# A change to a kernel

A Trainium2 kernel in Tile. Each change is traced through the code before it is run; then its result is given, and at the end why.

## The inputs

The reference program's inputs, by name, type and shape:

~~~text
L0_attn_a_x: float32 [4, 1024, 256]
L0_attn_a_kernel: float32 [3, 16, 256, 64]
L0_attn_a_WO: float32 [1, 1024, 256]
L0_attn_b_w_down_q: float32 [128, 256]
L0_attn_b_w_down_kv: float32 [128, 256]
L0_attn_b_w_up_q: float32 [1024, 128]
L0_attn_b_w_up_k: float32 [1024, 128]
L0_attn_b_w_up_v: float32 [1024, 128]
L0_attn_b_w_out: float32 [256, 1024]
L0_attn_b_ln_scale: float32 [256]
L0_attn_b_ln_bias: float32 [256]
L0_ffn_w1: float32 [256, 1024]
L0_ffn_b1: float32 [1024]
L0_ffn_w2: float32 [1024, 256]
L0_ffn_b2: float32 [256]
~~~

## The kernel

This version passes the check below.

~~~python
from contextlib import ExitStack
import concourse.bass as bass
import concourse.tile as tile
from concourse import mybir
from concourse.bass import ts
from concourse.masks import make_identity
from concourse._compat import with_exitstack
F32 = mybir.dt.float32
AF = mybir.ActivationFunctionType
ALU = mybir.AluOpType
AX = mybir.AxisListType
PSUM = bass.MemoryType.PSUM
P = 128
B, S, D = 4, 1024, 256
H, DH = 16, 64
F = 1024
NC = D // P
NT = S // P
NF = F // P
QB = 512
NQB = S // QB
TQ = QB // P
SQ = 32
NG = P // SQ
HB = 2
NHB = NT // HB
LAG = 4
EPS = 1e-5
@with_exitstack
def hybrid_block_kernel(
    ctx: ExitStack,
    tc: tile.TileContext,
    x, wqkv_a, wo_a, wdq, wdkv, wuq, wuk, wuv, wo_b, ln_s, ln_b, w1, b1, w2, b2,
    rope_cos, rope_sin, out,
):
    nc = tc.nc
    ctx.enter_context(tc.manual_schedule())
    const = ctx.enter_context(tc.tile_pool(name="const", bufs=1))
    small = ctx.enter_context(tc.tile_pool(name="small", bufs=6))
    ps_sc = ctx.enter_context(tc.tile_pool(name="ps_sc", bufs=3, space=PSUM))
    ps_av = ctx.enter_context(tc.tile_pool(name="ps_av", bufs=1, space=PSUM))
    ps_mm = ctx.enter_context(tc.tile_pool(name="ps_mm", bufs=1, space=PSUM))
    xv = x.rearrange("(b t p) d -> b p t d", p=P, t=NT)
    ov = out.rearrange("(b t p) d -> b p t d", p=P, t=NT)
    xs = [const.tile([P, NT, D], F32, tag=f"x{b}", name=f"x{b}") for b in range(B)]
    for h in range(NQB):
        nc.sync.dma_start(xs[0][:, ts(h, TQ), :], xv[0, :, ts(h, TQ), :])
    ident = const.tile([P, P], F32, name="ident")
    make_identity(nc, ident)
    eps = const.tile([P, 1], F32, name="eps")
    nc.vector.memset(eps, EPS)
    b1_sb = const.tile([P, NF], F32, name="b1_sb")
    lns_sb = const.tile([P, NC], F32, name="lns_sb")
    lnb_sb = const.tile([P, NC], F32, name="lnb_sb")
    def load_rest():
        for b in range(1, B):
            nc.sync.dma_start(xs[b], xv[b])
        nc.gpsimd.dma_start(b1_sb, b1.rearrange("(c p) -> p c", p=P))
        nc.gpsimd.dma_start(lns_sb, ln_s.rearrange("(c p) -> p c", p=P))
        nc.gpsimd.dma_start(lnb_sb, ln_b.rearrange("(c p) -> p c", p=P))
    def row_stats(src, n):
        stats = small.tile([P, n, 6], F32, tag="stats", name="stats")
        mv = small.tile([P, n, 2], F32, tag="mv", name="mv")
        for t in range(n):
            nc.vector.bn_stats(stats[:, t, :], src[:, t, :])
            nc.vector.bn_aggr(mv[:, t, :], stats[:, t, :])
        return mv
    def inverse_std(mv, n):
        rstd = small.tile([P, n], F32, tag="rstd", name="rstd")
        nc.scalar.activation(rstd, mv[:, :, 1], AF.Sqrt, bias=eps)
        nc.vector.reciprocal(rstd, rstd)
        return rstd
    def normalize(dst, src, mv, rstd, n):
        for t in range(n):
            nc.vector.tensor_scalar(
                dst[:, t, :], src[:, t, :], mv[:, t, 0:1], rstd[:, t : t + 1],
                op0=ALU.subtract, op1=ALU.mult,
            )
    def transposed(dst, src, c, affine=None):
        tr = ps_mm.tile([P, TQ, P], F32, tag="mm", name="tr")
        for t in range(TQ):
            nc.tensor.transpose(tr[:, t, :], src[:, t, ts(c, P)], ident)
        trf = tr.rearrange("p t q -> p (t q)")
        if affine is None:
            nc.scalar.copy(dst[:, c, :], trf)
        else:
            nc.scalar.activation(
                dst[:, c, :], trf, AF.Identity,
                scale=affine[0][:, c : c + 1], bias=affine[1][:, c : c + 1],
            )
    def paired(out, parts):
        for i, (lhsT, rhs) in enumerate(parts):
            for j in range(2):
                nc.tensor.matmul(
                    out[ts(j, DH)], lhsT[:, ts(j, DH)], rhs,
                    start=(i == 0), stop=(i == len(parts) - 1),
                )
    def attention(prep_batch, prep_pair, wo_sb, stack):
        pool = lambda name, bufs: stack.enter_context(tc.tile_pool(name=name, bufs=bufs))
        pp, tp, ptp, otp, tmp = pool("p", 2), pool("T", 2), pool("pT", 2), pool("oT", 2), pool("tmp", 1)
        wp = pool("wide", 1)
        pairs = [(b, pr) for b in range(B) for pr in range(NF)]
        steps = [(g, qs) for g in range(len(pairs)) for qs in range(NT)]
        n = len(steps)
        before, after = {}, {}
        tiles = {}
        for g, (b, pr) in enumerate(pairs):
            if pr == 0:
                for k, f in prep_batch(b):
                    before.setdefault(NT * g - 3 * NT + k if g else -2, []).append(f)
            got, work = prep_pair(b, pr)
            tiles[g] = got
            for k, f in work:
                before.setdefault(NT * g - NT + k if g else -2, []).append(f)
        sc, probs, total, wide, T, pT, av, oT = {}, {}, {}, {}, {}, {}, {}, {}
        def scores(s):
            g, qs = steps[s]
            qT, kT = tiles[g]["qT"], tiles[g]["kT"]
            for j in range(2):
                sc[s, j] = ps_sc.tile([P, S], F32, tag="sc", name="sc")
            for m in range(S // 512):
                for j in range(2):
                    rows = slice(j * DH, (j + 1) * DH)
                    nc.tensor.matmul(
                        sc[s, j][:, ts(m, 512)], qT()[rows, ts(qs, P)], kT()[rows, ts(m, 512)],
                        start=True, stop=True,
                    )
        def exponentials(s):
            h, q = divmod(s, HB)
            if q == 0:
                total[h] = small.tile([P, HB, 2], F32, tag="total", name="total")
            p = probs[s] = pp.tile([P, 2, S], F32, tag="p", name="p")
            for j in range(2):
                nmax = small.tile([P, 1], F32, tag="nmax", name="nmax")
                nc.vector.tensor_reduce(nmax, sc[s, j], AX.X, ALU.max, negate=True)
                nc.scalar.activation(
                    p[:, j, :], sc.pop((s, j)), AF.Exp, bias=nmax,
                    accum_out=total[h][:, q, j : j + 1],
                )
        def turn(s):
            h, q = divmod(s, HB)
            if q == 0:
                T[h] = tp.tile([P, NG, HB, 2 * NT, SQ], F32, tag="T", name="T")
            nc.vector.transpose(
                T[h][:, :, q, :, :].rearrange("p c k i -> p k c i"),
                probs.pop(s).rearrange("p j (k c i) -> p (j k) c i", c=NG, i=SQ),
            )
            if q == HB - 1:
                pT[h] = ptp.tile([P, NG, HB, 2 * NT, SQ], F32, tag="pT", name="pT")
                for a in range(NG):
                    for c in range(NG):
                        nc.sync.dma_start(pT[h][ts(c, SQ), a], T[h][ts(a, SQ), c])
                T.pop(h)
                nc.vector.reciprocal(total[h], total[h])
        def weigh(h, part):
            g = HB * h // NT
            v = tiles[g]["v"]()
            if part == 0:
                t = total.pop(h)
                wide[h] = wp.tile([P, HB, 2, DH], F32, tag="wide", name="wide")
                nc.gpsimd.tensor_copy(wide[h], t.unsqueeze(3).to_broadcast([P, HB, 2, DH]))
                av[h] = ps_av.tile([P, 2, HB * P], F32, tag="av", name="av")
            for k in range(part * NT // 2, (part + 1) * NT // 2):
                for j in range(2):
                    nc.tensor.matmul(
                        av[h][ts(j, DH), 0, :], v[:, k, ts(j, DH)], pT[h][:, :, :, j * NT + k, :],
                        start=(k == 0), stop=(k == NT - 1),
                    )
            if part == 1:
                for q in range(HB):
                    paired(av[h][:, 1, ts(q, P)], [(wide[h][:, q].rearrange("p j d -> p (j d)"), ident)])
                wide.pop(h)
                both = tmp.tile([P, 2, HB * P], F32, tag="both", name="both")
                nc.scalar.copy(both, av.pop(h))
                oT[h] = otp.tile([P, HB * P], F32, tag="oT", name="oT")
                nc.gpsimd.tensor_tensor(
                    oT[h].rearrange("p (q a i) -> p a q i", a=NG, i=SQ),
                    both[:, 0].rearrange("p (a q i) -> p a q i", a=NG, i=SQ),
                    both[:, 1].rearrange("p (q a i) -> p a q i", a=NG, i=SQ),
                    op=ALU.mult,
                )
                pT.pop(h)
        def project(h):
            g, t0 = divmod(HB * h, NT)
            b, pr = pairs[g]
            po = ps_mm.tile([P, HB, D], F32, tag="mm", name="po")
            for t in range(HB):
                paired(po[:, t, :], [(oT[h][:, ts(t, P)], wo_sb[:, pr, :])])
            oT.pop(h)
            got = tmp.tile([P, HB, D], F32, tag="tmp", name="got")
            nc.scalar.copy(got, po)
            xd = xs[b][:, t0 : t0 + HB, :]
            nc.gpsimd.tensor_add(xd, xd, got)
        for s in range(-2, n + LAG + 3):
            for f in before.get(s, ()):
                f()
            if 0 <= s + 1 < n:
                scores(s + 1)
            if 0 <= s + 1 < n:
                exponentials(s + 1)
            if 0 <= s < n:
                turn(s)
            h, part = divmod(s - LAG, HB)
            if 0 <= h < n // HB:
                weigh(h, part)
            if part == 0 and 0 <= h - 1 < n // HB:
                project(h - 1)
    def ffn(store):
        with tc.tile_pool(name="fw", bufs=1) as fw, tc.tile_pool(name="fx", bufs=2) as fx, \
                tc.tile_pool(name="fh", bufs=2) as fh, tc.tile_pool(name="fg", bufs=2) as fg:
            w1_sb = fw.tile([P, NC, F], F32, name="w1_sb")
            w2_sb = fw.tile([P, NF, D], F32, name="w2_sb")
            b2_sb = fw.tile([P, D], F32, name="b2_sb")
            nc.gpsimd.dma_start(b2_sb, b2.partition_broadcast(P))
            nc.gpsimd.dma_start(w1_sb, w1.rearrange("(c p) f -> p c f", p=P))
            nc.gpsimd.dma_start(w2_sb, w2.rearrange("(c p) d -> p c d", p=P))
            def normed(b, qb):
                xb = xs[b][:, ts(qb, TQ), :]
                mv = row_stats(xb, TQ)
                rstd = inverse_std(mv, TQ)
                xn = fx.tile([P, TQ, D], F32, tag="xn", name="xn")
                normalize(xn, xb, mv, rstd, TQ)
                for t in range(TQ):
                    nc.gpsimd.tensor_add(xb[:, t, :], xb[:, t, :], b2_sb)
                hT = fh.tile([P, NC, QB], F32, tag="hT", name="hT")
                for c in range(NC):
                    transposed(hT, xn, c)
                return hT
            blocks = [(b, qb) for b in range(B) for qb in range(NQB)]
            hT = normed(*blocks[0])
            for n, (b, qb) in enumerate(blocks):
                gT = fg.tile([P, NF, QB], F32, tag="gT", name="gT")
                for f in range(NF):
                    ph = ps_sc.tile([P, QB], F32, tag="sc", name="ph")
                    for c in range(NC):
                        nc.tensor.matmul(
                            ph, w1_sb[:, c, ts(f, P)], hT[:, c, :],
                            start=(c == 0), stop=(c == NC - 1),
                        )
                    nc.scalar.activation(gT[:, f, :], ph, AF.Gelu, bias=b1_sb[:, f : f + 1])
                if n + 1 < len(blocks):
                    hT = normed(*blocks[n + 1])
                for t2 in range(TQ // 2):
                    po = ps_av.tile([P, 2, D], F32, tag="av", name="po")
                    for t in range(2):
                        for f in range(NF):
                            nc.tensor.matmul(
                                po[:, t, :], gT[:, f, ts(2 * t2 + t, P)], w2_sb[:, f, :],
                                start=(f == 0), stop=(f == NF - 1),
                            )
                    t0 = qb * TQ + 2 * t2
                    xd = xs[b][:, t0 : t0 + 2, :]
                    nc.vector.tensor_add(xd, xd, po)
                if store:
                    nc.sync.dma_start(ov[b, :, ts(qb, TQ), :], xs[b][:, ts(qb, TQ), :])
    with ExitStack() as st:
        pool = lambda name, bufs: st.enter_context(tc.tile_pool(name=name, bufs=bufs))
        wa, hp, xp, qkp, vp = pool("wa", 1), pool("ha", 2), pool("xa", 1), pool("qk", 2), pool("v", 2)
        wqkv_sb = wa.tile([P, 3, NC, F], F32, name="wqkv_sb")
        wo_sb = wa.tile([P, NF, D], F32, name="wo_sb")
        for i in (1, 0, 2):
            nc.gpsimd.dma_start(wqkv_sb[:, i], wqkv_a[i].rearrange("(c p) f -> p c f", p=P))
        nc.gpsimd.dma_start(wo_sb, wo_a.rearrange("(c p) d -> p c d", p=P))
        load_rest()
        scale_a = 1.0 / (DH * DH * H)
        hTs = {}
        def batch_a(b):
            work = []
            for qb in range(NQB):
                xb = xs[b][:, ts(qb, TQ), :]
                k = {}
                def first(xb=xb, k=k):
                    k["mv"] = row_stats(xb, TQ)
                def second(k=k):
                    k["rstd"] = inverse_std(k["mv"], TQ)
                def third(xb=xb, k=k):
                    k["xn"] = xp.tile([P, TQ, D], F32, tag="xn", name="xn")
                    normalize(k["xn"], xb, k["mv"], k["rstd"], TQ)
                def turned(c, k=k, qb=qb):
                    if c == 0:
                        hTs[b, qb] = hp.tile([P, NC, QB], F32, tag=f"hT{qb}", name=f"hT{qb}")
                    transposed(hTs[b, qb], k["xn"], c)
                work += [(8 * qb, first), (8 * qb + 1, second), (8 * qb + 2, third)]
                work += [(8 * qb + 4 + c, lambda c=c, f=turned: f(c)) for c in range(NC)]
            return work
        def pair_a(b, pr):
            made = {}
            def qk(i, qb):
                name = ("qT", "kT")[i]
                if qb == 0:
                    made[name] = qkp.tile([P, S], F32, tag=name, name=name)
                pq = ps_mm.tile([P, QB], F32, tag="mm", name="pq")
                paired(pq, [(wqkv_sb[:, i, c, ts(pr, P)], hTs[b, qb][:, c, :]) for c in range(NC)])
                dst = made[name][:, ts(qb, QB)]
                if i == 0:
                    nc.scalar.mul(dst, pq, scale_a)
                else:
                    nc.scalar.copy(dst, pq)
            def values(qb):
                if qb == 0:
                    made["v"] = vp.tile([P, NT, P], F32, tag="v", name="v")
                pv = ps_mm.tile([P, TQ, P], F32, tag="mm", name="pv")
                for t in range(TQ):
                    paired(pv[:, t, :], [
                        (hTs[b, qb][:, c, ts(t, P)], wqkv_sb[:, 2, c, ts(pr, P)]) for c in range(NC)
                    ])
                nc.scalar.copy(made["v"][:, ts(qb, TQ), :], pv)
            work = [(2 * (1 - i) + qb, lambda i=i, qb=qb: qk(i, qb)) for i in (1, 0) for qb in range(NQB)]
            work += [(4 + qb, lambda qb=qb: values(qb)) for qb in range(NQB)]
            return {name: lambda name=name: made[name] for name in ("qT", "kT", "v")}, work
        attention(batch_a, pair_a, wo_sb, st)
    ffn(store=False)
    with ExitStack() as st:
        pool = lambda name, bufs: st.enter_context(tc.tile_pool(name=name, bufs=bufs))
        wb, hp, xp, rp = pool("wb", 1), pool("hb", 2), pool("xb", 1), pool("rope", 2)
        cp, qkp, vp = pool("cb", 1), pool("qk", 2), pool("v", 2)
        wd_sb = wb.tile([P, 2, NC, P], F32, name="wd_sb")
        wu_sb = wb.tile([P, 3, F], F32, name="wu_sb")
        wsw_sb = wb.tile([P, 2, F], F32, name="wsw_sb")
        wo_sb = wb.tile([P, NF, D], F32, name="wo_sb")
        cos_sb = wb.tile([P, S], F32, name="cos_sb")
        sin_sb = wb.tile([P, S], F32, name="sin_sb")
        for i, w in enumerate((wdq, wdkv)):
            nc.sync.dma_start(wd_sb[:, i], w.rearrange("(c p) r -> p c r", p=P))
        for i, w in enumerate((wuq, wuk, wuv)):
            nc.sync.dma_start(wu_sb[:, i, :], w)
        for j in range(2):
            nc.sync.dma_start(cos_sb[j * DH : (j + 1) * DH, :], rope_cos)
            nc.sync.dma_start(sin_sb[j * DH : (j + 1) * DH, :], rope_sin)
        nc.sync.dma_start(wo_sb, wo_b.rearrange("(c p) d -> p c d", p=P))
        for i in range(2):
            src = wu_sb[:, i, :].rearrange("p (n two) -> p n two", two=2)
            dst = wsw_sb[:, i, :].rearrange("p (n two) -> p n two", two=2)
            nc.gpsimd.tensor_copy(dst[:, :, 0], src[:, :, 1])
            nc.gpsimd.tensor_copy(dst[:, :, 1], src[:, :, 0])
        scale_b = 1.0 / 8.0
        cs = {}
        def batch_b(b):
            work = []
            for qb in range(NQB):
                xb = xs[b][:, ts(qb, TQ), :]
                k = {}
                def first(xb=xb, k=k):
                    mv = row_stats(xb, TQ)
                    k["mv"], k["rstd"] = mv, inverse_std(mv, TQ)
                def second(xb=xb, k=k):
                    x1 = k["x1"] = xp.tile([P, TQ, D], F32, tag="x1", name="x1")
                    normalize(x1, xb, k["mv"], k["rstd"], TQ)
                    nc.gpsimd.tensor_add(xb, xb, x1)
                def third(k=k):
                    mv = row_stats(k["x1"], TQ)
                    k["mv"], k["rstd"] = mv, inverse_std(mv, TQ)
                def fourth(k=k):
                    normalize(k["x1"], k["x1"], k["mv"], k["rstd"], TQ)
                def turned(c, k=k):
                    if c == 0:
                        k["hT"] = hp.tile([P, NC, QB], F32, tag="hT", name="hT")
                    transposed(k["hT"], k["x1"], c, affine=(lns_sb, lnb_sb))
                def down(i, k=k, qb=qb):
                    if qb == 0:
                        cs[b, i] = cp.tile([P, S], F32, tag=f"c{i}", name=f"c{i}")
                    pc = ps_mm.tile([P, QB], F32, tag="mm", name="pc")
                    paired(pc, [(wd_sb[:, i, c, :], k["hT"][:, c, :]) for c in range(NC)])
                    nc.scalar.copy(cs[b, i][:, ts(qb, QB)], pc)
                work += [(8 * qb + m, f) for m, f in enumerate((first, second, third, fourth))]
                work += [(8 * qb + 4 + c, lambda c=c, f=turned: f(c)) for c in range(NC)]
                work += [(2 * NT + 1 - i, lambda i=i, f=down: f(i)) for i in range(2)]
            return work
        def pair_b(b, pr):
            made = {}
            def qk(i, m):
                name = ("qT", "kT")[i]
                if m == 0:
                    made[name] = qkp.tile([P, S], F32, tag=name, name=name)
                cols = ts(m, QB // 2)
                pq = ps_mm.tile([P, 2, QB // 2], F32, tag="mm", name="pq")
                for r, w in enumerate((wu_sb, wsw_sb)):
                    paired(pq[:, r, :], [(w[:, i, ts(pr, P)], cs[b, i][:, cols])])
                dst = made[name][:, cols]
                t2 = rp.tile([P, 2, QB // 2], F32, tag="t2", name="t2")
                nc.scalar.mul(t2, pq, (scale_b, 1.0)[i])
                nc.gpsimd.tensor_mul(dst, t2[:, 0, :], cos_sb[:, cols])
                nc.gpsimd.tensor_mul(t2[:, 1, :], t2[:, 1, :], sin_sb[:, cols])
                nc.gpsimd.tensor_add(dst, dst, t2[:, 1, :])
            def values(qb):
                if qb == 0:
                    made["v"] = vp.tile([P, NT, P], F32, tag="v", name="v")
                pv = ps_mm.tile([P, TQ, P], F32, tag="mm", name="pv")
                for t in range(TQ):
                    paired(pv[:, t, :], [(cs[b, 1][:, ts(qb * TQ + t, P)], wu_sb[:, 2, ts(pr, P)])])
                nc.scalar.copy(made["v"][:, ts(qb, TQ), :], pv)
            work = [(m + 4 * (1 - i), lambda i=i, m=m: qk(i, m)) for i in (1, 0) for m in range(2 * NQB)]
            work += [(4 + 2 * qb, lambda qb=qb: values(qb)) for qb in range(NQB)]
            return {name: lambda name=name: made[name] for name in ("qT", "kT", "v")}, work
        attention(batch_b, pair_b, wo_sb, st)
    ffn(store=True)
def _rope_tables():
    import numpy as np
    base = 10000.0
    inv_freq = 1.0 / base ** (np.arange(0, DH, 2, dtype=np.float32) / DH)
    freqs = np.outer(np.arange(S, dtype=np.float32), inv_freq)
    cos = np.concatenate([np.cos(freqs), np.cos(freqs)], -1)[:, ::2]
    sin = np.concatenate([np.sin(freqs), np.sin(freqs)], -1)[:, ::2]
    cos = np.repeat(cos.T, 2, axis=0)
    sin = np.repeat(sin.T, 2, axis=0)
    sin[0::2] *= -1.0
    return cos.astype(np.float32), sin.astype(np.float32)
def kernel(**inputs):
    import numpy as np
    import concourse.bacc as bacc
    from concourse.bass_utils import run_bass_kernel_spmd
    given = {k: np.asarray(v) for k, v in inputs.items()}
    a, b, f = "L0_attn_a_", "L0_attn_b_", "L0_ffn_"
    cos, sin = _rope_tables()
    laid = {
        "x": given[a + "x"].reshape(B * S, D),
        "wqkv_a": given[a + "kernel"].transpose(0, 2, 1, 3).reshape(3, D, F),
        "wo_a": given[a + "WO"][0].reshape(DH, H, D).transpose(1, 0, 2).reshape(F, D),
        "wdq": given[b + "w_down_q"].T,
        "wdkv": given[b + "w_down_kv"].T,
        "wuq": given[b + "w_up_q"].T,
        "wuk": given[b + "w_up_k"].T,
        "wuv": given[b + "w_up_v"].T,
        "wo_b": given[b + "w_out"].T,
        "ln_s": given[b + "ln_scale"],
        "ln_b": given[b + "ln_bias"],
        "w1": given[f + "w1"],
        "b1": given[f + "b1"],
        "w2": given[f + "w2"],
        "b2": given[f + "b2"],
        "rope_cos": cos,
        "rope_sin": sin,
    }
    nc = bacc.Bacc("TRN2", target_bir_lowering=False, num_devices=1)
    arrays, args = {}, []
    for name, v in laid.items():
        arrays[f"in_{name}"] = v = np.ascontiguousarray(v)
        args.append(
            nc.dram_tensor(f"in_{name}", v.shape, mybir.dt.from_np(v.dtype), kind="ExternalInput").ap()
        )
    args.append(nc.dram_tensor("out_0", (B * S, D), F32, kind="ExternalOutput").ap())
    with tile.TileContext(nc) as tc:
        hybrid_block_kernel(tc, *args)
    r = run_bass_kernel_spmd(nc, [arrays], core_ids=[0])
    return r.results[0]["out_0"].reshape(B, S, D)
~~~

## The check

Each version is built for the chip and then run in the instruction-level simulator with its race detector on. The run must end, and the outputs must be finite and agree with the reference within bounds. A version can fail by a data race, a semaphore race, a deadlock, NaN or inf, wrong values, a read of memory that it has not written, or a refusal by the build. The simulator fills memory that was never written with NaN and refuses most reads of bytes that still belong to an earlier tile. Tile gives a tile its slot at its first write; tiles of one tag take their slots in the order in which the code first writes them, while other ready work may be reordered; a deadlock over slots is found when the kernel is built.

## Change 1, to the kernel above

~~~diff
--- before.py
+++ after.py
@@ -24,7 +24,7 @@
 NG = P // SQ
 HB = 2
 NHB = NT // HB
-LAG = 4
+LAG = 5
 EPS = 1e-5
 @with_exitstack
 def hybrid_block_kernel(
@@ -38,8 +38,7 @@
     const = ctx.enter_context(tc.tile_pool(name="const", bufs=1))
     small = ctx.enter_context(tc.tile_pool(name="small", bufs=6))
     ps_sc = ctx.enter_context(tc.tile_pool(name="ps_sc", bufs=3, space=PSUM))
-    ps_av = ctx.enter_context(tc.tile_pool(name="ps_av", bufs=1, space=PSUM))
-    ps_mm = ctx.enter_context(tc.tile_pool(name="ps_mm", bufs=1, space=PSUM))
+    ps_mm = ctx.enter_context(tc.tile_pool(name="ps_mm", bufs=2, space=PSUM))
     xv = x.rearrange("(b t p) d -> b p t d", p=P, t=NT)
     ov = out.rearrange("(b t p) d -> b p t d", p=P, t=NT)
     xs = [const.tile([P, NT, D], F32, tag=f"x{b}", name=f"x{b}") for b in range(B)]
@@ -92,7 +91,7 @@
         for i, (lhsT, rhs) in enumerate(parts):
             for j in range(2):
                 nc.tensor.matmul(
-                    out[ts(j, DH)], lhsT[:, ts(j, DH)], rhs,
+                    out[ts(j, DH)], lhsT[:, ts(j, DH)], rhs[j],
                     start=(i == 0), stop=(i == len(parts) - 1),
                 )
     def attention(prep_batch, prep_pair, wo_sb, stack):
@@ -102,17 +101,18 @@
         pairs = [(b, pr) for b in range(B) for pr in range(NF)]
         steps = [(g, qs) for g in range(len(pairs)) for qs in range(NT)]
         n = len(steps)
-        before, after = {}, {}
+        pieces = {}
         tiles = {}
         for g, (b, pr) in enumerate(pairs):
             if pr == 0:
-                for k, f in prep_batch(b):
-                    before.setdefault(NT * g - 3 * NT + k if g else -2, []).append(f)
-            got, work = prep_pair(b, pr)
-            tiles[g] = got
-            for k, f in work:
-                before.setdefault(NT * g - NT + k if g else -2, []).append(f)
-        sc, probs, total, wide, T, pT, av, oT = {}, {}, {}, {}, {}, {}, {}, {}
+                for k, place, f in prep_batch(b):
+                    at = (NT * g - 3 * NT + k, place) if g else (-2, 0)
+                    pieces.setdefault(at, []).append(f)
+            tiles[g], work = prep_pair(b, pr)
+            for k, place, f in work:
+                at = (NT * g - NT + k, place) if g else (-2, 0)
+                pieces.setdefault(at, []).append(f)
+        sc, probs, total, T, pT, oT = {}, {}, {}, {}, {}, {}
         def scores(s):
             g, qs = steps[s]
             qT, kT = tiles[g]["qT"], tiles[g]["kT"]
@@ -152,59 +152,54 @@
                         nc.sync.dma_start(pT[h][ts(c, SQ), a], T[h][ts(a, SQ), c])
                 T.pop(h)
                 nc.vector.reciprocal(total[h], total[h])
-        def weigh(h, part):
-            g = HB * h // NT
-            v = tiles[g]["v"]()
-            if part == 0:
-                t = total.pop(h)
-                wide[h] = wp.tile([P, HB, 2, DH], F32, tag="wide", name="wide")
-                nc.gpsimd.tensor_copy(wide[h], t.unsqueeze(3).to_broadcast([P, HB, 2, DH]))
-                av[h] = ps_av.tile([P, 2, HB * P], F32, tag="av", name="av")
-            for k in range(part * NT // 2, (part + 1) * NT // 2):
-                for j in range(2):
-                    nc.tensor.matmul(
-                        av[h][ts(j, DH), 0, :], v[:, k, ts(j, DH)], pT[h][:, :, :, j * NT + k, :],
-                        start=(k == 0), stop=(k == NT - 1),
-                    )
-            if part == 1:
-                for q in range(HB):
-                    paired(av[h][:, 1, ts(q, P)], [(wide[h][:, q].rearrange("p j d -> p (j d)"), ident)])
-                wide.pop(h)
-                both = tmp.tile([P, 2, HB * P], F32, tag="both", name="both")
-                nc.scalar.copy(both, av.pop(h))
-                oT[h] = otp.tile([P, HB * P], F32, tag="oT", name="oT")
-                nc.gpsimd.tensor_tensor(
-                    oT[h].rearrange("p (q a i) -> p a q i", a=NG, i=SQ),
-                    both[:, 0].rearrange("p (a q i) -> p a q i", a=NG, i=SQ),
-                    both[:, 1].rearrange("p (q a i) -> p a q i", a=NG, i=SQ),
-                    op=ALU.mult,
-                )
-                pT.pop(h)
+        def weigh(h):
+            v = tiles[HB * h // NT]["v"]()
+            t = total.pop(h)
+            wide = wp.tile([P, HB, 2, DH], F32, tag="wide", name="wide")
+            nc.gpsimd.tensor_copy(wide, t.unsqueeze(3).to_broadcast([P, HB, 2, DH]))
+            av = ps_mm.tile([P, 2, HB * P], F32, tag="mm", name="av")
+            paired(av[:, 0], [
+                (v[:, k], [pT[h][:, :, :, j * NT + k, :] for j in range(2)]) for k in range(NT)
+            ])
+            pT.pop(h)
+            for q in range(HB):
+                paired(av[:, 1, ts(q, P)], [(wide[:, q].rearrange("p j d -> p (j d)"), [ident] * 2)])
+            both = tmp.tile([P, 2, HB * P], F32, tag="both", name="both")
+            nc.scalar.copy(both, av)
+            oT[h] = otp.tile([P, HB * P], F32, tag="oT", name="oT")
+            nc.gpsimd.tensor_tensor(
+                oT[h].rearrange("p (q a i) -> p a q i", a=NG, i=SQ),
+                both[:, 0].rearrange("p (a q i) -> p a q i", a=NG, i=SQ),
+                both[:, 1].rearrange("p (q a i) -> p a q i", a=NG, i=SQ),
+                op=ALU.mult,
+            )
         def project(h):
             g, t0 = divmod(HB * h, NT)
             b, pr = pairs[g]
             po = ps_mm.tile([P, HB, D], F32, tag="mm", name="po")
             for t in range(HB):
-                paired(po[:, t, :], [(oT[h][:, ts(t, P)], wo_sb[:, pr, :])])
+                paired(po[:, t, :], [(oT[h][:, ts(t, P)], [wo_sb[:, pr, :]] * 2)])
             oT.pop(h)
             got = tmp.tile([P, HB, D], F32, tag="tmp", name="got")
             nc.scalar.copy(got, po)
             xd = xs[b][:, t0 : t0 + HB, :]
             nc.gpsimd.tensor_add(xd, xd, got)
-        for s in range(-2, n + LAG + 3):
-            for f in before.get(s, ()):
+        for s in range(-2, n + LAG + 2):
+            for f in pieces.get((s, 0), ()):
                 f()
             if 0 <= s + 1 < n:
                 scores(s + 1)
+            h, second = divmod(s - LAG + 1, HB)
+            if not second and 0 <= h - 1 < n // HB:
+                project(h - 1)
+            for f in pieces.get((s, 1), ()):
+                f()
             if 0 <= s + 1 < n:
                 exponentials(s + 1)
             if 0 <= s < n:
                 turn(s)
-            h, part = divmod(s - LAG, HB)
-            if 0 <= h < n // HB:
-                weigh(h, part)
-            if part == 0 and 0 <= h - 1 < n // HB:
-                project(h - 1)
+            if second and 0 <= h < n // HB:
+                weigh(h)
     def ffn(store):
         with tc.tile_pool(name="fw", bufs=1) as fw, tc.tile_pool(name="fx", bufs=2) as fx, \
                 tc.tile_pool(name="fh", bufs=2) as fh, tc.tile_pool(name="fg", bufs=2) as fg:
@@ -241,7 +236,7 @@
                 if n + 1 < len(blocks):
                     hT = normed(*blocks[n + 1])
                 for t2 in range(TQ // 2):
-                    po = ps_av.tile([P, 2, D], F32, tag="av", name="po")
+                    po = ps_mm.tile([P, 2, D], F32, tag="mm", name="po")
                     for t in range(2):
                         for f in range(NF):
                             nc.tensor.matmul(
@@ -280,8 +275,8 @@
                     if c == 0:
                         hTs[b, qb] = hp.tile([P, NC, QB], F32, tag=f"hT{qb}", name=f"hT{qb}")
                     transposed(hTs[b, qb], k["xn"], c)
-                work += [(8 * qb, first), (8 * qb + 1, second), (8 * qb + 2, third)]
-                work += [(8 * qb + 4 + c, lambda c=c, f=turned: f(c)) for c in range(NC)]
+                work += [(8 * qb + m, 0, f) for m, f in enumerate((first, second, third))]
+                work += [(8 * qb + 4 + 2 * c, 0, lambda c=c, f=turned: f(c)) for c in range(NC)]
             return work
         def pair_a(b, pr):
             made = {}
@@ -290,23 +285,29 @@
                 if qb == 0:
                     made[name] = qkp.tile([P, S], F32, tag=name, name=name)
                 pq = ps_mm.tile([P, QB], F32, tag="mm", name="pq")
-                paired(pq, [(wqkv_sb[:, i, c, ts(pr, P)], hTs[b, qb][:, c, :]) for c in range(NC)])
+                paired(pq, [
+                    (wqkv_sb[:, i, c, ts(pr, P)], [hTs[b, qb][:, c, :]] * 2) for c in range(NC)
+                ])
                 dst = made[name][:, ts(qb, QB)]
                 if i == 0:
                     nc.scalar.mul(dst, pq, scale_a)
                 else:
                     nc.scalar.copy(dst, pq)
-            def values(qb):
-                if qb == 0:
+            def values(m):
+                if m == 0:
                     made["v"] = vp.tile([P, NT, P], F32, tag="v", name="v")
-                pv = ps_mm.tile([P, TQ, P], F32, tag="mm", name="pv")
-                for t in range(TQ):
+                pv = ps_mm.tile([P, 2, P], F32, tag="mm", name="pv")
+                for t in range(2):
+                    qb, tt = divmod(2 * m + t, TQ)
                     paired(pv[:, t, :], [
-                        (hTs[b, qb][:, c, ts(t, P)], wqkv_sb[:, 2, c, ts(pr, P)]) for c in range(NC)
+                        (hTs[b, qb][:, c, ts(tt, P)], [wqkv_sb[:, 2, c, ts(pr, P)]] * 2)
+                        for c in range(NC)
                     ])
-                nc.scalar.copy(made["v"][:, ts(qb, TQ), :], pv)
-            work = [(2 * (1 - i) + qb, lambda i=i, qb=qb: qk(i, qb)) for i in (1, 0) for qb in range(NQB)]
-            work += [(4 + qb, lambda qb=qb: values(qb)) for qb in range(NQB)]
+                nc.scalar.copy(made["v"][:, ts(m, 2), :], pv)
+            work = [
+                (4 * (1 - i) + 2 * qb, 0, lambda i=i, qb=qb: qk(i, qb)) for i in (1, 0) for qb in range(NQB)
+            ]
+            work += [(4 + 2 * m, 1, lambda m=m: values(m)) for m in range(NT // 2)]
             return {name: lambda name=name: made[name] for name in ("qT", "kT", "v")}, work
         attention(batch_a, pair_a, wo_sb, st)
     ffn(store=False)
@@ -360,11 +361,11 @@
                     if qb == 0:
                         cs[b, i] = cp.tile([P, S], F32, tag=f"c{i}", name=f"c{i}")
                     pc = ps_mm.tile([P, QB], F32, tag="mm", name="pc")
-                    paired(pc, [(wd_sb[:, i, c, :], k["hT"][:, c, :]) for c in range(NC)])
+                    paired(pc, [(wd_sb[:, i, c, :], [k["hT"][:, c, :]] * 2) for c in range(NC)])
                     nc.scalar.copy(cs[b, i][:, ts(qb, QB)], pc)
-                work += [(8 * qb + m, f) for m, f in enumerate((first, second, third, fourth))]
-                work += [(8 * qb + 4 + c, lambda c=c, f=turned: f(c)) for c in range(NC)]
-                work += [(2 * NT + 1 - i, lambda i=i, f=down: f(i)) for i in range(2)]
+                work += [(8 * qb + m, 0, f) for m, f in enumerate((first, second, third, fourth))]
+                work += [(8 * qb + 4 + 2 * c, 0, lambda c=c, f=turned: f(c)) for c in range(NC)]
+                work += [(2 * NT + 2 * (1 - i), 0, lambda i=i, f=down: f(i)) for i in range(2)]
             return work
         def pair_b(b, pr):
             made = {}
@@ -375,22 +376,26 @@
                 cols = ts(m, QB // 2)
                 pq = ps_mm.tile([P, 2, QB // 2], F32, tag="mm", name="pq")
                 for r, w in enumerate((wu_sb, wsw_sb)):
-                    paired(pq[:, r, :], [(w[:, i, ts(pr, P)], cs[b, i][:, cols])])
+                    paired(pq[:, r, :], [(w[:, i, ts(pr, P)], [cs[b, i][:, cols]] * 2)])
                 dst = made[name][:, cols]
                 t2 = rp.tile([P, 2, QB // 2], F32, tag="t2", name="t2")
                 nc.scalar.mul(t2, pq, (scale_b, 1.0)[i])
                 nc.gpsimd.tensor_mul(dst, t2[:, 0, :], cos_sb[:, cols])
                 nc.gpsimd.tensor_mul(t2[:, 1, :], t2[:, 1, :], sin_sb[:, cols])
                 nc.gpsimd.tensor_add(dst, dst, t2[:, 1, :])
-            def values(qb):
-                if qb == 0:
+            def values(m):
+                if m == 0:
                     made["v"] = vp.tile([P, NT, P], F32, tag="v", name="v")
-                pv = ps_mm.tile([P, TQ, P], F32, tag="mm", name="pv")
-                for t in range(TQ):
-                    paired(pv[:, t, :], [(cs[b, 1][:, ts(qb * TQ + t, P)], wu_sb[:, 2, ts(pr, P)])])
-                nc.scalar.copy(made["v"][:, ts(qb, TQ), :], pv)
-            work = [(m + 4 * (1 - i), lambda i=i, m=m: qk(i, m)) for i in (1, 0) for m in range(2 * NQB)]
-            work += [(4 + 2 * qb, lambda qb=qb: values(qb)) for qb in range(NQB)]
+                pv = ps_mm.tile([P, 2, P], F32, tag="mm", name="pv")
+                for t in range(2):
+                    lhsT = cs[b, 1][:, ts(2 * m + t, P)]
+                    paired(pv[:, t, :], [(lhsT, [wu_sb[:, 2, ts(pr, P)]] * 2)])
+                nc.scalar.copy(made["v"][:, ts(m, 2), :], pv)
+            units = [lambda i=i, m=m: qk(i, m) for i in (1, 0) for m in range(2 * NQB)]
+            units += [lambda m=m: values(m) for m in range(NT // 2)]
+            places = [(0, 0), (0, 1), (0, 1), (2, 0), (2, 1), (4, 0), (4, 1), (6, 0)]
+            places += [(4, 1), (6, 1), (6, 1), (6, 1)]
+            work = [(k, place, f) for (k, place), f in zip(places, units)]
             return {name: lambda name=name: made[name] for name in ("qT", "kT", "v")}, work
         attention(batch_b, pair_b, wo_sb, st)
     ffn(store=True)
~~~

### Trace

1. Hunks in order.
- `LAG = 5`: loop offsets.
- `ps_av` goes; `ps_mm` has `bufs=2`, tag "mm".
- `paired` uses `rhs[j]`.
- `pieces`, keyed by (step, place), replaces `before`; the `wide` and `av` dicts go.
- `weigh(h)` is one piece, with `av` under tag "mm" and `wide` local; `project` wraps its rhs; the step loop is reordered.
- ffn: `po` moves to tag "mm".
- `batch_a`, `pair_a`: new steps, values in four pieces of two blocks.
- `batch_b`, `pair_b`: new steps, a `places` list, the same values split.

2. PSUM space and names. `sc` is [P, 1024] fp32, 4096 bytes or 2 banks, times 3 = 6. The largest "mm" tile is 512 fp32 = 2 KiB, one bank, times 2 = 2. Total 8 of 8. Every `ps_av` use (weigh, ffn) is rewritten. No SBUF pool changes size.

3. Is any `paired` caller left with a bare AP, so that `rhs[j]` would index it? Callers: weigh (a two-entry list of pT views, and `[ident] * 2`), project, qk a, values a, down, qk b, values b. Each passes a two-entry list. In weigh, lhsT `v[:, k]` is [128, 128], cut to 64 columns; rhs is `pT[h][:, :, :, j * NT + k, :]`, 4·2·32 = 256 columns; out is `av[:, 0]` cut to [64, 256]. The j halves pair with `j * NT + k` as the removed code did. Shapes agree.

4. Accumulation bits in the shared bank. `av` holds two column halves of one bank. For k = 0 both j use start; j=0 covers partitions 0-63 and j=1 covers 64-127, so different quadrants. The Trainium skill's PSUM page says a first matmul clears the bits, not the data, over its bank and written quadrants. The `av[:, 1, ts(q, P)]` groups start only after k = 7 on the same queue, when the first group needs no more adds. In values, t=0 finishes c=0,1 before t=1 starts; in qk b each r is a single matmul per j; ffn finishes f=0..7 for t=0 before t=1. No open group is cleared.

5. Loop arithmetic. `divmod(s - LAG + 1, HB)` is divmod(s-4, 2). weigh(h) runs at s = 2h+5, project(h) at s = 2h+6. Trip s=-2: (-3, 0), h-1 = -4, skipped. s=5: weigh(0). s=6: h=1, project(0). With n=256 the last h is 127: weigh at 259, project at 260; the range ends at 262. All 128 are done, and `second` and `h` are set before the later test in the same trip.

6. Is `pT` with two slots enough? `pT[h]` is first written in turn at s=2h+1; `pT[h-2]` is last read by weigh(h-2) at s = 2(h-2)+5 = 2h+1, later in the same trip. For h=2: turn(5) issues DMAs that must await weigh(0). The blocked queue is sync, which carries nothing else within attention. weigh(0) needs `pT[0]` (DMAs earlier on sync), `total[0]`, `v` and one mm bank; none waits on `pT[2]`. DVE's next use of a T slot held by those DMAs is turn(8), after weigh(0). So the forward wait resolves with no cycle. The removed code's last read, part 1, also came at 2h+5.

7. Can the two mm banks lock up? Each unit allocates one mm tile, fills it on PE and evacuates it with ACT (DVE for ffn's `po`) before the next unit in text. A third tile waits on the evacuation of a unit two earlier. Now scores sits before project: PE waits in scores(s+1) for exp(s), issued on ACT in the previous trip, ahead of project's ACT copy. The weigh `both` copy waits on PE matmuls and on `wide`; the GpSimd copy into `wide` waits on `total[h]`, reciprocated on DVE at 2h+1, and on weigh(h-1)'s matmuls. All of these point backward in text, so no cycle forms. ffn alternates two tr tiles and two po tiles the same way.

8. `total` has 6 buffers: written from trip 2h-1, read at 2h+5. By then totals h to h+3 exist, four. `oT`: weigh(h+1) at 2h+7 follows project(h) at 2h+6. `wide`, `both` and `tmp`, one buffer each, are used up within one unit.

9. `v` slots. In pair_a the pieces run at 8g-8+{4,6,8,10} = 8g-4 to 8g+2. First weigh of pair g: h=4g, s=8g+5, after all four writes. Last: h=4g+3, s=8g+11. `v[g+2]` is first written at 8g+12, one trip later. For g=0 all pieces run at -2. In the values copy, m=3 gives blocks 6,7: qb=1, tt=2,3, written to `ts(3, 2)`. All eight blocks are covered.

10. qT, kT in pair_a: k at 8g-8 and 8g-6, q at 8g-4 and 8g-2; scores(8g) runs in trip 8g-1. `kT[g-2]` was last read by scores(8g-9) in trip 8g-10, before 8g-8. hT: turned at k=4,6,12,14, i.e. up to 8g-10 for a batch's first pair, before 8g-8. Its `xn` single buffer: third for qb=1 at k=10, after turned at 6. `hTs[b]` is last read at 64b+58, while its slot is retaken at 64(b+2)-20 = 64b+108.

11. pair_b: 12 units (4 K, 4 Q, 4 values) against 8+4 = 12 places. K: (0,0),(0,1),(0,1),(2,0). Q: (2,1),(4,0),(4,1),(6,0). values: (4,1),(6,1)×3. m=0 comes first in every group, so `made` is set before use; the latest, 8g-2, precedes trip 8g-1. `v[g]` first written at 8g-4, while `v[g-2]` was last read at 8g-5.

12. `cs` has one buffer per tag. down(1) runs at 8g-24+16 = 8g-8 and down(0) at 8g-6, both place 0. The old batch's last pair reads at 8(g-1)-8+6 = 8g-10 at latest. New readers: K m=0 at (8g-8, 0) is appended after the batch's pieces, so both qb halves of down(1) precede it; Q m=0 at (8g-6, place 1) follows down(0) in place 0. K reads `cs[b, 1]`, Q `cs[b, 0]`, values `cs[b, 1]`. For g=0 list order at (-2, 0) gives batch, then pair. hT: two tiles at k=4 and 12, both read at 16 and 18, two buffers. x1: fourth at 3, turned 4 and 6, second for qb=1 at 9. Every reader has its writer.

13. Engine legality: GpSimd reads only SBUF (`both`, `wide`, `got`); mm tiles are read by ACT or DVE. Tags in different banks do not collide, and one tile's accesses are ordered by data dependence.

14. Weighing: no fault found. The riskiest access is the write of `pT[h]` at s=2h+1 ahead of weigh(h-2) in the same trip; `if second and 0 <= h < n // HB: weigh(h)` supplies the release on PE, which the blocked sync queue does not hold up. Next is `cs`, closed by `2 * NT + 2 * (1 - i)` against 8g-10. The forecast is that the version passes.

Verdict before the run: it passes the check (chance of passing: 91 in 100).

### Result

The version passed the check. It also gave the right result on a Trainium2 chip.

## Why change 1 passed

A near version deadlocked:

~~~text
DeadlockException: Deadlock detected!
Tile v_615 (needed by I-625, InstTensorCopy from kernel.py::306) is waiting for a slot of tag 'v' (without tag= or offset=, a tile's tag is its name) of pool 'v' (bufs=2); all of that tag's slots are held by v_218, v_286.
Tile sc_636 (needed by I-638, InstMatmult from kernel.py::124) is waiting for a slot of tag 'sc' (without tag= or offset=, a tile's tag is its name) of pool 'ps_sc' (bufs=3); all of that tag's slots are held by sc_601, sc_602, sc_635.
If the tiles on a line above must be live at the same time, raise bufs= for their tag or give some of them another tag.
  line 447, in kernel: with tile.TileContext(nc) as tc:
~~~

From that version to this one:

~~~diff
--- before.py
+++ after.py
@@ -308,5 +308,5 @@
                 (4 * (1 - i) + 2 * qb, 0, lambda i=i, qb=qb: qk(i, qb)) for i in (1, 0) for qb in range(NQB)
             ]
-            work += [(2 * m, 1, lambda m=m: values(m)) for m in range(NT // 2)]
+            work += [(4 + 2 * m, 1, lambda m=m: values(m)) for m in range(NT // 2)]
             return {name: lambda name=name: made[name] for name in ("qT", "kT", "v")}, work
         attention(batch_a, pair_a, wo_sb, st)
@@ -392,9 +392,9 @@
                     paired(pv[:, t, :], [(lhsT, [wu_sb[:, 2, ts(pr, P)]] * 2)])
                 nc.scalar.copy(made["v"][:, ts(m, 2), :], pv)
-            work = [
-                (4 * (1 - i) + 2 * (m // 2), m % 2, lambda i=i, m=m: qk(i, m))
-                for i in (1, 0) for m in range(2 * NQB)
-            ]
-            work += [(2 * m, 1, lambda m=m: values(m)) for m in range(NT // 2)]
+            units = [lambda i=i, m=m: qk(i, m) for i in (1, 0) for m in range(2 * NQB)]
+            units += [lambda m=m: values(m) for m in range(NT // 2)]
+            places = [(0, 0), (0, 1), (0, 1), (2, 0), (2, 1), (4, 0), (4, 1), (6, 0)]
+            places += [(4, 1), (6, 1), (6, 1), (6, 1)]
+            work = [(k, place, f) for (k, place), f in zip(places, units)]
             return {name: lambda name=name: made[name] for name in ("qT", "kT", "v")}, work
         attention(batch_b, pair_b, wo_sb, st)
~~~

The tight place is the `v` slot. `vp` has two buffers, so `v` of pair g needs the slot of pair g-2, last read by that pair's fourth `weigh`, in trip 8g-5. In pair_a the line `work += [(4 + 2 * m, 1, lambda m=m: values(m)) for m in range(NT // 2)]` writes `v` first in trip 8g-4, one trip later; in pair_b the first values place, `(4, 1)`, gives the same trip.

The near version used `(2 * m, 1, ...)`: first write in trip 8g-8. For pair 2 that is trip 8, while pair 0 is read until `weigh(3)` in trip 11. The message shows it: `v_615`, needed by the copy I-625, waits while `v_218` and `v_286` (likely pairs 0 and 1) hold both slots. Behind that copy on ScalarE stand the `exponentials` that would free `sc`. So `sc_636`, needed by the matmul I-638 (likely `scores(10)` in trip 9), finds three slots held, and the `weigh` calls that would release `v` are queued behind it on TensorE. The rule that slots are taken at the first write, in code order, comes from the check's text; the Trainium skill's PSUM page states the strict FIFO for ScalarE and the program order of matmuls.

The trace in hindsight. Step 9 decided it, with step 11 for the second half: `v` of pair g+2 is first written in trip 8g+12, the last read of pair g is in trip 8g+11; recounted, both hold. One slip stands in step 13: GpSimd does not read `wide`, it writes it from `total[h]`, which is in SBUF too, so the step's conclusion holds. Step 14 ranked `pT` and `cs` as the riskiest and left out `v`, whose margin is one trip and which the near version broke; the queue consequence on ScalarE was not spelled out. The run settles the doubts on the `pT` wait inside one trip, the reuse of `cs` and the shared PSUM bank groups, in the simulator and, by the right result there, on the chip.

To carry over. When pieces that write a rotating tile are moved to other steps of a hand-ordered pipeline, compare the trip of the first write with the trip of the last read of the tile whose slot it takes, and see which in-order queue the waiting write would block.
